# # Software pipeline of the two-layer graph kernel moved one graph further ahead: reassigned PSUM banks, new step order on the tensor, scalar and vector engines, interleaved vector work

A Trainium2 kernel in raw Bass, reviewed for correctness before it was run.

## The reference

~~~python
import numpy as np
import jax
import jax.numpy as jnp
def _softmax(x, axis=-1):
    return jax.nn.softmax(x, axis=axis)
def _gelu(x):
    return jax.nn.gelu(x, approximate=True)
def _silu(x):
    return jax.nn.silu(x)
def _sigmoid(x):
    return jax.nn.sigmoid(x)
def _layernorm(x, axis=-1, eps=1e-05):
    m = jnp.mean(x, axis=axis, keepdims=True)
    v = jnp.var(x, axis=axis, keepdims=True)
    return (x - m) / jnp.sqrt(v + eps)
def _scatter_add(tgt, idx, src, axis=0):
    return tgt.at[idx].add(src)
def _segment_sum(src, seg, n):
    return jax.ops.segment_sum(src, seg, n)
kernel_name = 'mk_adj_resnorm_d2_adj_r2_476b26'
def setup_inputs(seed: int=0):
    np.random.seed(seed)
    _w = jnp.asarray
    def _rec_inputs():
        import jax
        import jax.numpy as jnp
        _gk = jax.random.key(seed)
        x = -0.0002928 + 1 * jax.random.normal(jax.random.fold_in(_gk, 1), (16, 512, 256), jnp.float32)
        _a = jax.random.bernoulli(jax.random.fold_in(_gk, 2), 0.0078125, (16, 512, 512))
        _a = jnp.logical_or(_a, jnp.swapaxes(_a, -1, -2))
        _a = jnp.logical_or(_a, jnp.eye(512, dtype=bool))
        _af = _a.astype(jnp.float32)
        _af = _af * jax.random.uniform(jax.random.fold_in(_gk, 3), (16, 512, 512), jnp.float32, 0.05, 1)
        adj = _af
        return (x, adj)
    x, adj = _rec_inputs()
    def _L0_gnn_setup():
        import jax, jax.numpy as jnp
        import numpy as np
        B, N, DIN, DOUT, K = (4, 1024, 256, 256, 3)
        key = jax.random.key(seed)
        ks = jax.random.split(key, 8)
        X = jax.random.normal(ks[0], (B, N, DIN), dtype=jnp.float32)
        A = jax.random.uniform(ks[1], (B, N, N), dtype=jnp.float32)
        Wv = jax.random.normal(ks[2], (DIN, DOUT), dtype=jnp.float32) * 0.02
        bv = jax.random.normal(ks[3], (DOUT,), dtype=jnp.float32) * 0.02
        aw = jax.random.normal(ks[4], (2 * DOUT, 1), dtype=jnp.float32) * 0.05
        ab = jax.random.normal(ks[5], (1,), dtype=jnp.float32) * 0.05
        Wk = jax.random.normal(ks[6], (K, DIN, DOUT), dtype=jnp.float32) * 0.02
        bk = jax.random.normal(ks[7], (K, DOUT), dtype=jnp.float32) * 0.02
        return {'X': X, 'A': A, 'Wv': Wv, 'bv': bv, 'aw': aw, 'ab': ab, 'Wk': Wk, 'bk': bk}
    _L0_gnn_all = _L0_gnn_setup()
    _L0_gnn_in = {k: v for k, v in _L0_gnn_all.items() if k in ('Wv', 'bv', 'aw', 'ab', 'Wk', 'bk')}
    del _L0_gnn_all
    def _L1_gnn_setup():
        import jax, jax.numpy as jnp
        import numpy as np
        EPS_LN = 1e-05
        def hypergraph_conv(x, adj, W, b):
            N, C, _ = adj.shape
            H = (adj != 0).astype(x.dtype)
            w = adj.reshape(N, -1)[:, :C]
            xw = jnp.einsum('ncd,hd->nch', x, W)
            Dn = jnp.einsum('nce,ne->nc', H, w)
            Dn = jnp.where(Dn > 0, 1.0 / Dn, 0.0)
            Be = H.sum(axis=1)
            Be = jnp.where(Be > 0, 1.0 / Be, 0.0)
            m = Be[:, :, None] * jnp.einsum('nce,nch->neh', H, xw)
            out = Dn[:, :, None] * jnp.einsum('nce,neh->nch', H, m)
            return out + b
        def layer_norm(x, g, b):
            mu = jnp.mean(x, axis=-1, keepdims=True)
            var = jnp.var(x, axis=-1, keepdims=True)
            return (x - mu) * jax.lax.rsqrt(var + EPS_LN) * g + b
        key = jax.random.key(seed)
        ks = jax.random.split(key, 4)
        N, C, Din, Dh, Dout = (16, 512, 256, 512, 256)
        x = jax.random.normal(ks[0], (N, C, Din), dtype=jnp.float32)
        adj = jax.random.uniform(ks[1], (N, C, C), dtype=jnp.float32, minval=0.1, maxval=1.0)
        W1 = jax.random.normal(ks[2], (Dh, Din), dtype=jnp.float32) * (1.0 / np.sqrt(Din))
        b1 = jnp.zeros((Dh,), dtype=jnp.float32)
        gamma = jnp.ones((Dh,), dtype=jnp.float32)
        beta = jnp.zeros((Dh,), dtype=jnp.float32)
        W2 = jax.random.normal(ks[3], (Dout, Dh), dtype=jnp.float32) * (1.0 / np.sqrt(Dh))
        b2 = jnp.zeros((Dout,), dtype=jnp.float32)
        return {'x': x, 'adj': adj, 'W1': W1, 'b1': b1, 'gamma': gamma, 'beta': beta, 'W2': W2, 'b2': b2}
    _L1_gnn_all = _L1_gnn_setup()
    _L1_gnn_in = {k: v for k, v in _L1_gnn_all.items() if k in ('W1', 'b1', 'gamma', 'beta', 'W2', 'b2')}
    del _L1_gnn_all
    return {'x': x, 'adj': adj, 'L0_gnn_Wv': _L0_gnn_in['Wv'], 'L0_gnn_bv': _L0_gnn_in['bv'], 'L0_gnn_aw': _L0_gnn_in['aw'], 'L0_gnn_ab': _L0_gnn_in['ab'], 'L0_gnn_Wk': _L0_gnn_in['Wk'], 'L0_gnn_bk': _L0_gnn_in['bk'], 'L1_gnn_W1': _L1_gnn_in['W1'], 'L1_gnn_b1': _L1_gnn_in['b1'], 'L1_gnn_gamma': _L1_gnn_in['gamma'], 'L1_gnn_beta': _L1_gnn_in['beta'], 'L1_gnn_W2': _L1_gnn_in['W2'], 'L1_gnn_b2': _L1_gnn_in['b2']}
def reference(x, adj, L0_gnn_Wv, L0_gnn_bv, L0_gnn_aw, L0_gnn_ab, L0_gnn_Wk, L0_gnn_bk, L1_gnn_W1, L1_gnn_b1, L1_gnn_gamma, L1_gnn_beta, L1_gnn_W2, L1_gnn_b2):
    import jax
    import jax.numpy as jnp
    def _L0_gnn_ref(X, A, Wv, bv, aw, ab, Wk, bk):
        import jax, jax.numpy as jnp
        import numpy as np
        B, N, DIN, DOUT, K = (4, 1024, 256, 256, 3)
        d = Wv.shape[1]
        Xw = X @ Wv + bv
        sj = Xw @ aw[:d, 0]
        si = Xw @ aw[d:, 0]
        e = jax.nn.leaky_relu(sj[:, None, :] + si[:, :, None] + ab[0], negative_slope=0.2)
        alpha_matrix = A * jnp.exp(e)
        transition = alpha_matrix / (jnp.sum(alpha_matrix, axis=-1, keepdims=True) + 1e-12)
        H = jnp.zeros(X.shape[:-1] + (d,), dtype=X.dtype)
        Xk = X
        for k in range(Wk.shape[0]):
            H = H + Xk @ Wk[k] + bk[k]
            Xk = jnp.einsum('bij,bjd->bid', transition, Xk)
        return jax.nn.relu(H)
    def _L1_gnn_ref(x, adj, W1, b1, gamma, beta, W2, b2):
        import jax, jax.numpy as jnp
        import numpy as np
        EPS_LN = 1e-05
        def hypergraph_conv(x, adj, W, b):
            N, C, _ = adj.shape
            H = (adj != 0).astype(x.dtype)
            w = adj.reshape(N, -1)[:, :C]
            xw = jnp.einsum('ncd,hd->nch', x, W)
            Dn = jnp.einsum('nce,ne->nc', H, w)
            Dn = jnp.where(Dn > 0, 1.0 / Dn, 0.0)
            Be = H.sum(axis=1)
            Be = jnp.where(Be > 0, 1.0 / Be, 0.0)
            m = Be[:, :, None] * jnp.einsum('nce,nch->neh', H, xw)
            out = Dn[:, :, None] * jnp.einsum('nce,neh->nch', H, m)
            return out + b
        def layer_norm(x, g, b):
            mu = jnp.mean(x, axis=-1, keepdims=True)
            var = jnp.var(x, axis=-1, keepdims=True)
            return (x - mu) * jax.lax.rsqrt(var + EPS_LN) * g + b
        h = jax.nn.relu(hypergraph_conv(x, adj, W1, b1))
        h = layer_norm(h, gamma, beta)
        y = hypergraph_conv(h, adj, W2, b2)
        return y + x
    x = _layernorm(x + _L0_gnn_ref(x, adj, L0_gnn_Wv, L0_gnn_bv, L0_gnn_aw, L0_gnn_ab, L0_gnn_Wk, L0_gnn_bk), axis=-1)
    x = _layernorm(x + _L1_gnn_ref(x, adj, L1_gnn_W1, L1_gnn_b1, L1_gnn_gamma, L1_gnn_beta, L1_gnn_W2, L1_gnn_b2), axis=-1)
    return x
_drawn_inputs = setup_inputs
def setup_inputs(seed=0):
    import zlib
    import numpy as np
    out = dict(_drawn_inputs(seed))
    spreads = {'L1_gnn_b1': (0.0, 0.1),
     'L1_gnn_gamma': (1.0, 0.2),
     'L1_gnn_beta': (0.0, 0.1),
     'L1_gnn_b2': (0.0, 0.1)}
    factors = {'L0_gnn_Wv': 3.674, 'L0_gnn_bv': 22.336, 'L0_gnn_aw': 3.733}
    for name, (base, spread) in spreads.items():
        noise = np.random.default_rng([zlib.crc32(name.encode()), seed]).standard_normal(out[name].shape)
        drawn = base * np.exp(spread * noise) if base else spread * noise
        out[name] = jnp.asarray(drawn.astype(out[name].dtype))
    for name, factor in factors.items():
        out[name] = (out[name] * factor).astype(out[name].dtype)
    return out
~~~

## The kernel before

This version passed the check below.

Parts that the change does not touch are left out, as marked.

~~~python
from contextlib import ExitStack
import concourse.bass as bass
from concourse import mybir
P = 128
F32 = mybir.dt.float32
F32R = mybir.dt.float32r
ALU = mybir.AluOpType
ACT = mybir.ActivationFunctionType
AX_X = mybir.AxisListType.X
DMA = 16
class Count:
    def __init__(self, sem, per, unit=1):
        self.sem, self.per, self.unit = sem, per, unit
    def value(self, n, k):
        return (n * self.per + k) * self.unit
class Graph:
    def __init__(self, n, parity):
        self.n, self.parity = n, parity
def wait(engine, count, n, k):
    value = count.value(n, k)
    if isinstance(value, int) and value <= 0:
        return
    engine.wait_ge(count.sem, value)
def gnn_resnorm(nc, x, adj, Wv, bv, aw, ab, Wk, bk, W1, b1, gamma, beta, W2, b2, out):
    G, N, D = x.shape
    HID = W1.shape[0]
    NB, DB, HB = N // P, D // P, HID // P
    EPS = 1e-5
    NEG = 0.2
    DA = D + 2
    LN_STEPS = 2 * NB + 2
    assert N == 512 and HID == 512 and D == 256 and G % 2 == 0
    with ExitStack() as ctx:
        def sb(name, shape, dt=F32):
            return ctx.enter_context(nc.sbuf_tensor(name, shape, dt))
        def sem(name):
            return ctx.enter_context(nc.semaphore(name))
# ... lines 38 to 86 left out
        hw_lo = ut_lo[:, :, :].rearrange("p d (a c) -> p (d a) c", c=D)
        y = hw
        stats2, moments2 = sb("stats2", [P, NB, 6]), sb("moments2", [P, NB, 2])
        var2, rstd2 = sb("var2", [P, NB]), sb("rstd2", [P, NB])
        pb = [ctx.enter_context(nc.psum_tensor(f"pb{i}", [P, 512], F32)) for i in range(4)]
        pc = [ctx.enter_context(nc.psum_tensor(f"pc{i}", [P, 512], F32)) for i in range(4)]
        bank_xt = [pb[0], pb[1]]
        bank_a = [pb[2], pb[3], pb[0], pb[1]]
        bank_si = pb[2]
        bank_l0 = [pb[3], pb[0], pb[1], pb[2]]
        M_ORDER = (2, 3, 0, 1)
        bank_l1 = [pc[2], pc[3], pc[0], pc[1]]
        ident_done = sem("ident_done")
        score_in, wk_in, w1_in, w2_in, rows_in = (
            sem(s) for s in ("score_in", "wk_in", "w1_in", "w2_in", "rows_in"))
        set_dve = sem("set_dve")
        set_act = sem("set_act")
        set_pe = sem("set_pe")
        set_pool = sem("set_pool")
# ... lines 106 to 153 left out
        bv_f = h[:, 2, 0:D]
        ab_f = h[:, 2, D:D + 1]
        gamma_f = h[:, 3, :]
        beta_f = x1[:, 0:2, :].rearrange("p a c -> p (a c)")
        bk_f = x1_b2[0][:, 0:3, :]
        bw_rep = si_rep[:, 0:2, :]
        def f32(ap):
            return ap.bitcast(F32)
        block = ctx.enter_context(nc.Block())
        def all_graphs(engine, pair):
            pair(None, Graph(0, 0))
            pair(Graph(0, 0), Graph(1, 1))
            with engine.Fori(0, (G - 2) // 2) as i:
                pair(Graph(i * 2 + 1, 1), Graph(i * 2 + 2, 0))
                pair(Graph(i * 2 + 2, 0), Graph(i * 2 + 3, 1))
            pair(Graph(G - 1, (G - 1) % 2), None)
        @block.sync
        def _(sp):
            def across(row):
                return row.partition_broadcast(P)
            sp.dma_start(wv_f, Wv.rearrange("(k p) c -> p k c", p=P)).then_inc(score_in, DMA)
            sp.dma_start(aw_f, across(aw.rearrange("a b -> (a b)"))).then_inc(score_in, DMA)
            sp.dma_start(bv_f, across(bv)).then_inc(score_in, DMA)
            sp.dma_start(ab_f, across(ab)).then_inc(score_in, DMA)
            def load_x(n, parity):
                sp.dma_start(x_in[parity][:, :, :],
                             x[bass.ds(n, 1), :, :].rearrange("g (r p) c -> p (g r) c", p=P)
                             ).then_inc(x_loaded.sem, DMA)
            def load_adj(n):
                sp.dma_start(adj_in[:, :, :],
                             adj[bass.ds(n, 1), :, :].rearrange("g (r p) c -> p (g r) c", p=P)
                             ).then_inc(adj_loaded.sem, DMA)
                sp.dma_start(w_row[:, :], adj[bass.ds(n, 1), 0:1, :].rearrange("g a c -> (g a c)")
                             .partition_broadcast(P)).then_inc(w_loaded.sem, DMA)
# ... lines 188 to 208 left out
            def store(g):
                wait(sp, out_done, g.n, NB)
                sp.dma_start(out[bass.ds(g.n, 1), :, :].rearrange("g (r p) c -> p (g r) c", p=P),
                             y[:, :, :]).then_inc(stored.sem, DMA)
            def pair(second, first, more=True):
                adj_of(first)
                if more:
# ... lines 216 to 227 left out
        def _(pe):
            def product(bank, terms, signal, width=None):
                for t, (left, right) in enumerate(terms):
                    last = nc.tensor.matmul(bank[:, 0:right.shape[-1]], left, right,
                                            start=(t == 0), stop=(t == len(terms) - 1))
                last.then_inc(signal, 1)
            def transposes(bank, blocks, signal):
                for t, block_in in enumerate(blocks):
                    last = nc.tensor.transpose(bank[:, t * P:(t + 1) * P], block_in, ident[:, :])
                last.then_inc(signal, 1)
            def cols(ap, k, b):
                return ap[:, k, b * P:(b + 1) * P]
            def transpose_x(g):
                xs = x_in[g.parity]
                wait(pe, x_loaded, g.n, 1)
                for k in range(DB):
                    wait(pe, hop2_read, g.n - 1, 2 + k)
                    transposes(bank_xt[k], [cols(xs, r, k) for r in range(NB)], xt_ps.sem)
            def project_a(g):
                wait(pe, xt_hi_done, g.n, DB)
                wait(pe, xt_lo_done, g.n, DB)
                for r in range(NB):
                    if r == 0:
                        wait(pe, hop2_read, g.n - 1, NB)
                    product(bank_a[r], [(cols(a, k, r), b[:, k, :]) for k in range(DB)
                                        for a, b in ((xt_hi, wa_hi), (xt_hi, wa_lo), (xt_lo, wa_hi))],
                            proj_a.sem)
            def transpose_si(g):
                wait(pe, si_rep_done, g.n, 1)
                wait(pe, y2_lo_done, g.n, 1)
                transposes(bank_si, [si_rep[:, r, :] for r in range(NB)], si_ps.sem)
            def transpose_adj(g):
                wait(pe, adj_loaded, g.n, 1)
                for j in range(NB):
                    if j < NB - 1:
                        wait(pe, y2_lo_done, g.n, j + 2)
                        wait(pe, scores_done, g.n, j + 2)
                    else:
                        wait(pe, si_rows, g.n, 2)
                    transposes(bank_l0[j], [cols(adj_in, r, j) for r in range(NB)], adj_t.sem)
            def project_b(g):
                for r in range(NB):
                    wait(pe, alpha_done, g.n, r + 1)
                    product(bank_l0[r], [(cols(a, k, r), b[:, k, :]) for k in range(DB)
                                         for a, b in ((xt_hi, wb_hi), (xt_hi, wb_lo), (xt_lo, wb_hi))],
                            proj_b.sem)
            def hop_one(g):
                wait(pe, al_hi_done, g.n, NB)
                wait(pe, al_lo_done, g.n, NB)
                for r in range(NB):
                    wait(pe, y10_done, g.n, r + 1)
                    product(bank_l0[r], [(cols(a, j, r), b[:, j, :]) for j in range(NB)
                                         for a, b in ((al_hi, y2_hi), (al_hi, y2_lo), (al_lo, y2_hi))],
                            hop1.sem)
            def hop_two(g, *rows):
                wait(pe, v_hi_done, g.n, 2)
                wait(pe, v_lo_done, g.n, 2)
                for r in rows:
                    product(bank_l0[r], [(cols(a, j, r), b[:, j, :]) for j in range(NB)
                                         for a, b in ((al_hi, v_hi), (al_hi, v_lo), (al_lo, v_hi))],
                            hop2.sem)
            def edges_of_x(g):
                wait(pe, inc_done, g.n, 1)
                wait(pe, x1_hi_done, g.n, 2)
                wait(pe, x1_lo_done, g.n, 2)
                for t, e in enumerate(M_ORDER):
                    wait(pe, y_done, g.n - 1, t + 1)
                    product(pc[e], [(cols(inc, c, e), b[:, c, :]) for c in range(NB) for b in (x1_hi, x1_lo)],
                            m_ps.sem)
            def nodes_of_m(g):
                wait(pe, m_hi_done, g.n, NB)
                wait(pe, m_lo_done, g.n, NB)
# ... lines 300 to 310 left out
            def transpose_h(g):
                wait(pe, h_done, g.n, NB)
                for k in range(HB):
                    wait(pe, z_done, g.n, k + 1)
                    transposes(bank_l1[k], [cols(h, c, k) for c in range(NB)], ht_ps.sem)
            def hidden_out(g):
                wait(pe, ht_hi_done, g.n, HB)
                wait(pe, ht_lo_done, g.n, HB)
                for c in range(NB):
                    product(bank_l1[c], [(cols(a, k, c), b[:, k, :]) for k in range(HB)
                                         for a, b in ((ht_hi, w2c_hi), (ht_hi, w2c_lo), (ht_lo, w2c_hi))],
                            hw_ps.sem)
            def edges_of_hw(g):
                wait(pe, hw_hi_done, g.n, NB)
                wait(pe, hw_lo_done, g.n, NB)
                for e in range(NB):
                    product(bank_l1[e], [(cols(inc, c, e), b[:, c, :]) for c in range(NB) for b in (hw_hi, hw_lo)],
                            m2_ps.sem)
            def nodes_of_m2(g):
                wait(pe, m2_hi_done, g.n, NB)
                wait(pe, m2_lo_done, g.n, NB)
# ... lines 332 to 339 left out
            for b in range(2):
                for t in range(4):
                    k, o = 2 * b + t // 2, t % 2
                    last = nc.tensor.transpose(pc[2 + b][:, t * P:(t + 1) * P], w2_g[:, o, k * P:(k + 1) * P],
                                               ident[:, :])
                last.then_inc(set_pe, 1)
            transposes(pb[2], [bw_rep[:, o, :] for o in range(DB)], set_pe)
            pe.wait_ge(set_dve, SET_END)
            pe.wait_ge(set_act, SET_ACT_END)
            def pair(second, first):
                for step, g, *rows in ((transpose_x, first), (edges_of_x, second), (project_a, first),
                                (nodes_of_m, second), (transpose_si, first), (transpose_adj, first),
                                (hidden, second), (project_b, first), (transpose_h, second),
                                (hop_one, first), (hidden_out, second), (hop_two, first, 0, 1),
                                (edges_of_hw, second), (hop_two, first, 2, 3), (nodes_of_m2, second)):
                    if g is not None:
                        step(g, *rows)
            all_graphs(pe, pair)
        @block.scalar
        def _(act):
            def copy(dst, src, signal, scale=1.0):
                nc.scalar.activation(dst, src, ACT.Copy, scale=scale).then_inc(signal, 1)
            def x_hi(g):
                for k in range(DB):
                    wait(act, xt_ps, g.n, k + 1)
                    copy(xt_hi[:, k, :], bank_xt[k][:, :], xt_hi_done.sem)
            def proj_a_hi(g):
                for r in range(NB):
                    wait(act, proj_a, g.n, r + 1)
                    copy(y2_hi[:, r, 0:D], bank_a[r][:, 0:D], y2_hi_done.sem)
            def score_rows(g):
                wait(act, si_ps, g.n, 1)
                wait(act, lrelu_done, g.n - 1, NB)
                copy(si_row[:, :], bank_si[:, :], si_rows.sem)
                copy(si_row2[:, :], bank_si[:, :], si_rows.sem, scale=NEG)
            def exps(g):
                for j in range(NB):
                    wait(act, lrelu_done, g.n, j + 1)
                    nc.scalar.activation(alpha[:, j, :], alpha[:, j, :], ACT.Exp,
                                         bias=score2[:, j:j + 1]).then_inc(exp_done.sem, 1)
            def alpha_hi(g):
                for j in range(NB):
                    wait(act, alpha_done, g.n, j + 1)
                    copy(al_hi[:, j, :], alpha[:, j, :], al_hi_done.sem)
            def proj_b_out(g):
                for r in range(NB):
                    wait(act, proj_b, g.n, r + 1)
                    if r == 0:
                        wait(act, x1_done, g.n - 1, NB)
                    copy(y10[:, r, :], bank_l0[r][:, :], y10_done.sem)
            def v_part_hi(g):
                for s in range(2):
                    wait(act, v_done, g.n, 2 * s + 2)
                    copy(v_hi[:, 2 * s:2 * s + 2, :], y10[:, 2 * s:2 * s + 2, 0:D], v_hi_done.sem)
            def x1_part_hi(g):
                wait(act, m_ps, g.n - 1, NB)
                for s in range(2):
                    wait(act, x1_done, g.n, 2 * s + 2)
                    copy(x1_hi[:, 2 * s:2 * s + 2, 0:D], x1[:, 2 * s:2 * s + 2, :], x1_hi_done.sem)
                wait(act, y_done, g.n - 2, NB)
                copy(x1_b2[g.parity][:, :, :], x1[:, :, :], x1_twice.sem, scale=2.0)
            def m_part_hi(g):
                for t, e in enumerate(M_ORDER):
                    wait(act, be_done, g.n, 2 * t + 2)
                    copy(m_hi[:, e, :], pc[e][:, 0:D], m_hi_done.sem, scale=be[:, e:e + 1])
            def ut_part_hi(g):
                for d in range(DB):
                    wait(act, ut_ps, g.n, d + 1)
                    copy(ut_hi[:, d, :], pc[d][:, :], ut_hi_done.sem)
            def relu_h(g):
                for c in range(NB):
                    wait(act, z_done, g.n, c + 1)
                    nc.scalar.activation(h[:, c, :], h[:, c, :], ACT.Relu).then_inc(h_done.sem, 1)
            def ht_part_hi(g):
                for k in range(HB):
                    wait(act, ht_ps, g.n, k + 1)
                    copy(ht_hi[:, k, :], bank_l1[k][:, :], ht_hi_done.sem)
            def hw_part_hi(g):
                for c in range(NB):
                    wait(act, hw_done, g.n, c + 1)
                    copy(hw_hi[:, c, :], hw[:, c, :], hw_hi_done.sem)
            def m2_part_hi(g):
                for e in range(NB):
                    wait(act, m2_ps, g.n, e + 1)
                    copy(m_hi[:, e, :], bank_l1[e][:, 0:D], m2_hi_done.sem, scale=be[:, e:e + 1])
            act.wait_ge(set_dve, SET_SCORE)
            act.wait_ge(wk_in, 3 * DMA)
            copy(wa_hi[:, :, :], wa_f, set_act)
            copy(wb_hi[:, :, :], wb_f, set_act)
            for d in range(DB):
                act.wait_ge(set_pe, d + 1)
                copy(w1t_hi[:, d, :], pc[d][:, :], set_act)
            for b in range(2):
                act.wait_ge(set_pe, DB + b + 1)
                copy(w2c_hi[:, 2 * b:2 * b + 2, :], pc[2 + b][:, :].rearrange("p (k c) -> p k c", c=D), set_act)
            act.wait_ge(set_pe, DB + 3)
            copy(bw_row[:, :], pb[2][:, 0:D], set_act)
            def pair(second, first):
                for step, g, *rows in ((x_hi, first), (m_part_hi, second), (proj_a_hi, first), (ut_part_hi, second),
                                (score_rows, first), (exps, first), (alpha_hi, first), (relu_h, second),
                                (proj_b_out, first), (ht_part_hi, second), (v_part_hi, first),
                                (hw_part_hi, second), (m2_part_hi, second), (x1_part_hi, first)):
                    if g is not None:
                        step(g, *rows)
            all_graphs(act, pair)
        @block.vector
        def _(dve):
            def lo_of(dst, src, hi, signal):
                nc.vector.tensor_tensor(dst, src, f32(hi), ALU.subtract).then_inc(signal, 1)
            def x_lo(g):
                for k in range(DB):
                    wait(dve, xt_hi_done, g.n, k + 1)
                    lo_of(xt_lo[:, k, :], bank_xt[k][:, :], xt_hi[:, k, :], xt_lo_done.sem)
            def proj_a_lo(g):
                for r in range(NB):
                    wait(dve, y2_hi_done, g.n, r + 1)
                    nc.vector.tensor_tensor(scores[:, r, :], bank_a[r][:, D:DA], score_const[:, :],
                                            ALU.add).then_inc(scores_done.sem, 1)
                    lo_of(y2_lo[:, r, :], bank_a[r][:, 0:D], y2_hi[:, r, 0:D], y2_lo_done.sem)
                wait(dve, scores_done, g.n, NB)
                nc.vector.tensor_copy(si_rep[:, :, :], scores[:, :, 1:2].to_broadcast([P, NB, P])
                                      ).then_inc(si_rep_done.sem, 1)
                nc.vector.tensor_scalar(score8[:, :], scores[:, :, 0], 1.0 - NEG, None, ALU.mult
                                        ).then_inc(score_cols.sem, 1)
                nc.vector.tensor_scalar(score2[:, :], scores[:, :, 0], NEG, None, ALU.mult
                                        ).then_inc(score_cols.sem, 1)
            def lrelu(g):
                wait(dve, si_rows, g.n, 2)
                wait(dve, score_cols, g.n, 2)
                for j in range(NB):
                    if j == 0:
                        wait(dve, al_lo_done, g.n - 1, NB)
                    nc.vector.scalar_tensor_tensor(alpha[:, j, :], si_row[:, :], score8[:, j:j + 1],
                                                   si_row2[:, :], ALU.add, ALU.max).then_inc(lrelu_done.sem, 1)
            def incidence_t(g):
                for j in range(NB):
                    wait(dve, adj_t, g.n, j + 1)
                    nc.vector.tensor_scalar(inc_t[g.parity][:, j, :], bank_l0[j][:, :], 0.0, None,
                                            ALU.not_equal).then_inc(inc_t_done.sem, 1)
            def alphas(g):
                for j in range(NB):
                    wait(dve, exp_done, g.n, j + 1)
                    nc.vector.tensor_tensor(alpha[:, j, :], bank_l0[j][:, :], alpha[:, j, :],
                                            ALU.mult).then_inc(alpha_done.sem, 1)
            def first_hop(g):
                for r in range(NB):
                    wait(dve, hop1, g.n, r + 1)
                    nc.vector.tensor_scalar(rowsum[:, r:r + 1], bank_l0[r][:, D:D + 1], 1e-12, None,
                                            ALU.add).then_inc(rowinv_done.sem, 1)
                    wait(dve, rowinv_done, g.n, 2 * r + 1)
                    nc.vector.reciprocal(rowinv[:, r:r + 1], rowsum[:, r:r + 1]).then_inc(rowinv_done.sem, 1)
                    wait(dve, rowinv_done, g.n, 2 * r + 2)
                    nc.vector.scalar_tensor_tensor(y10[:, r, 0:D], bank_l0[r][:, 0:D], rowinv[:, r:r + 1],
                                                   y10[:, r, 0:D], ALU.mult, ALU.add).then_inc(v_done.sem, 1)
            def second_hop(g, *rows):
                wait(dve, bias_done, g.n, 1)
                for r in rows:
                    wait(dve, hop2, g.n, r + 1)
                    nc.vector.scalar_tensor_tensor(y10[:, r, D:2 * D], bank_l0[r][:, 0:D], rowinv[:, r:r + 1],
                                                   y10[:, r, D:2 * D], ALU.mult, ALU.add
                                                   ).then_inc(hop2_read.sem, 1)
                    wait(dve, hop2_read, g.n, r + 1)
                    nc.vector.scalar_tensor_tensor(y10[:, r, D:2 * D], y10[:, r, D:2 * D], 0.0,
                                                   x_in[g.parity][:, r, :], ALU.max, ALU.add
                                                   ).then_inc(res_done.sem, 1)
                    moments(g, y10[:, r, D:2 * D], res_done, stats0, moments0, var0, ln0, r)
            def moments(g, src, made, stats, mean_var, var, ln, r):
# ... lines 507 to 512 left out
                if r == NB - 1:
                    wait(dve, ln, g.n, 2 * NB - 1)
                    nc.vector.tensor_scalar(var[:, 0:r], mean_var[:, 0:r, 1], EPS, None,
                                            ALU.add).then_inc(ln.sem, 1)
                    nc.vector.bn_aggr(mean_var[:, r, :], stats[:, r, :]).then_inc(ln.sem, 1)
                    wait(dve, ln, g.n, 2 * NB + 1)
                    nc.vector.tensor_scalar(var[:, r:r + 1], mean_var[:, r, 1:2], EPS, None,
                                            ALU.add).then_inc(ln.sem, 1)
            def normalise(g, dst, src, mean_var, rstd, done):
                for r in range(NB):
                    nc.vector.tensor_scalar(dst(r), src(r), mean_var[:, r, 0:1], rstd[:, r:r + 1],
                                            ALU.subtract, ALU.mult).then_inc(done.sem, 1)
            def x1_out(g):
                wait(dve, rstd0_done, g.n, 1)
                wait(dve, x1_twice, g.n - 1, 1)
                normalise(g, lambda r: x1[:, r, :], lambda r: y10[:, r, D:2 * D], moments0, rstd0, x1_done)
            def x1_part_lo(g, s):
                wait(dve, x1_hi_done, g.n, s + 1)
                lo_of(x1_lo[:, 2 * s:2 * s + 2, :], x1[:, 2 * s:2 * s + 2, :],
                      x1_hi[:, 2 * s:2 * s + 2, 0:D], x1_lo_done.sem)
            def incidence(g):
                wait(dve, m2_ps, g.n - 1, NB)
                wait(dve, adj_loaded, g.n, 1)
                nc.vector.tensor_scalar(inc[:, :, :], adj_in[:, :, :], 0.0, None,
                                        ALU.not_equal).then_inc(inc_done.sem, 1)
            def node_degrees(g):
                wait(dve, w_loaded, g.n, 1)
                total, no_edge, safe, inverse = (deg[:, i, :] for i in range(4))
                for r in range(NB):
                    if r:
                        wait(dve, dn_sum, g.n, r)
                    nc.vector.scalar_tensor_tensor(masked[:, :], adj_in[:, r, :], 0.0, w_row[:, :],
                                                   ALU.not_equal, ALU.mult,
                                                   accum_out=total[:, r:r + 1]).then_inc(dn_sum.sem, 1)
                wait(dve, dn_sum, g.n, NB)
                nc.vector.tensor_scalar(no_edge, total, 0.0, None, ALU.is_le).then_inc(dn_step.sem, 1)
                wait(dve, dn_step, g.n, 1)
                nc.vector.scalar_tensor_tensor(safe, total, 0.0, no_edge, ALU.max, ALU.add
                                               ).then_inc(dn_step.sem, 1)
                wait(dve, dn_step, g.n, 2)
                nc.vector.reciprocal(inverse, safe).then_inc(dn_step.sem, 1)
                wait(dve, dn_step, g.n, 3)
                nc.vector.tensor_tensor(safe, no_edge, inverse, ALU.mult).then_inc(dn_step.sem, 1)
                wait(dve, dn_step, g.n, 4)
                nc.vector.tensor_tensor(dn[g.parity][:, :], inverse, safe, ALU.subtract
                                        ).then_inc(dn_step.sem, 1)
            def m_part_lo(g):
                def inverse(t):
                    e = M_ORDER[t]
# ... lines 562 to 568 left out
                    wait(dve, m_hi_done, g.n, t + 1)
                    nc.vector.scalar_tensor_tensor(m_lo[:, e, :], pc[e][:, 0:D], be[:, e:e + 1],
                                                   f32(m_hi[:, e, :]), ALU.mult, ALU.subtract
                                                   ).then_inc(m_lo_done.sem, 1)
                for t in range(NB):
                    inverse(t)
                    if t:
                        part(t - 1)
                part(NB - 1)
            def ut_part_lo(g):
                for d in range(DB):
                    wait(dve, ut_hi_done, g.n, d + 1)
                    lo_of(ut_lo[:, d, :], pc[d][:, :], ut_hi[:, d, :], ut_lo_done.sem)
            def z_out(g):
                wait(dve, dn_step, g.n, 5)
                for c in range(NB):
                    wait(dve, z_ps, g.n, c + 1)
                    nc.vector.scalar_tensor_tensor(h[:, c, :], bank_l1[c][:, :], dn[g.parity][:, c:c + 1],
                                                   b1_row[:, :], ALU.mult, ALU.add).then_inc(z_done.sem, 1)
            def h_moments(g):
                for c in range(NB):
                    moments(g, h[:, c, :], h_done, stats1, moments1, var1, ln1, c)
            def ht_part_lo(g):
                for k in range(HB):
                    wait(dve, ht_hi_done, g.n, k + 1)
                    lo_of(ht_lo[:, k, :], bank_l1[k][:, :], ht_hi[:, k, :], ht_lo_done.sem)
            def hw_out(g):
                wait(dve, rstd1_done, g.n, 1)
                wait(dve, stored, g.n - 1, 1)
                for c in range(NB):
                    wait(dve, hw_ps, g.n, c + 1)
                    nc.vector.scalar_tensor_tensor(hw[:, c, :], bank_l1[c][:, 0:D], rstd1[:, c:c + 1],
                                                   bw_row[:, :], ALU.mult, ALU.add).then_inc(hw_done.sem, 1)
            def m2_part_lo(g):
                for e in range(NB):
                    wait(dve, m2_hi_done, g.n, e + 1)
                    nc.vector.scalar_tensor_tensor(m_lo[:, e, :], bank_l1[e][:, 0:D], be[:, e:e + 1],
                                                   f32(m_hi[:, e, :]), ALU.mult, ALU.subtract
                                                   ).then_inc(m2_lo_done.sem, 1)
            def y_out(g, c):
                wait(dve, x1_b2_done, g.n, 1)
                wait(dve, y_ps, g.n, c + 1)
                nc.vector.scalar_tensor_tensor(y[:, c, :], bank_l1[c][:, 0:D], dn[g.parity][:, c:c + 1],
                                               x1_b2[g.parity][:, c, :], ALU.mult, ALU.add
                                               ).then_inc(y_done.sem, 1)
            def y_moments(g):
                for c in range(NB):
                    moments(g, y[:, c, :], y_done, stats2, moments2, var2, ln2, c)
            def result(g):
                wait(dve, rstd2_done, g.n, 1)
                normalise(g, lambda r: y[:, r, :], lambda r: y[:, r, :], moments2, rstd2, out_done)
            steps = [0]
            def then(instruction, wait_for_it=False):
                steps[0] += 1
                instruction.then_inc(set_dve, 1)
                if wait_for_it:
                    dve.wait_ge(set_dve, steps[0])
            def dot(dst, a, b):
                then(nc.vector.scalar_tensor_tensor(masked[:, 0:a.shape[-1]], a, 1.0, b, ALU.mult, ALU.mult,
# ... lines 628 to 661 left out
            for b in range(2):
                dve.wait_ge(set_act, 5 + b)
                then(nc.vector.tensor_tensor(w2c_lo[:, 2 * b:2 * b + 2, :],
                                             pc[2 + b][:, :].rearrange("p (k c) -> p k c", c=D),
                                             f32(w2c_hi[:, 2 * b:2 * b + 2, :]), ALU.subtract))
            dve.wait_ge(rows_in, 3 * DMA)
            then(nc.vector.tensor_tensor(bk_row[:, :], bk_f[:, 0, :], bk_f[:, 1, :], ALU.add), True)
            then(nc.vector.tensor_tensor(bk_row[:, :], bk_row[:, :], bk_f[:, 2, :], ALU.add), True)
            assert steps[0] == SET_END
            def pair(second, first):
                for step, g, *rows in (
                        (x_lo, first), (m_part_lo, second), (proj_a_lo, first), (ut_part_lo, second),
                        (node_degrees, first), (lrelu, first), (incidence_t, first), (alphas, first),
                        (z_out, second), (h_moments, second), (ht_part_lo, second),
                        (first_hop, first), (hw_out, second),
                        (second_hop, first, 0, 1), (m2_part_lo, second), (incidence, first),
                        (second_hop, first, 2, 3), (y_out, second, 0), (x1_out, first),
                        (y_out, second, 1), (x1_part_lo, first, 0), (y_out, second, 2),
                        (x1_part_lo, first, 1), (y_out, second, 3), (y_moments, second), (result, second)):
                    if g is not None:
                        step(g, *rows)
            all_graphs(dve, pair)
        @block.gpsimd
        def _(pool):
            def alpha_lo(g):
                for j in range(NB):
                    wait(pool, al_hi_done, g.n, j + 1)
                    if j == 0:
                        wait(pool, hop2, g.n - 1, NB)
                    nc.gpsimd.tensor_tensor(al_lo[:, j, :], alpha[:, j, :], f32(al_hi[:, j, :]),
                                            ALU.subtract).then_inc(al_lo_done.sem, 1)
            def v_part_lo(g):
                for s in range(2):
                    wait(pool, v_hi_done, g.n, s + 1)
                    nc.gpsimd.tensor_tensor(v_lo[:, 2 * s:2 * s + 2, :], y10[:, 2 * s:2 * s + 2, 0:D],
                                            f32(v_hi[:, 2 * s:2 * s + 2, :]), ALU.subtract
                                            ).then_inc(v_lo_done.sem, 1)
            def hw_part_lo(g):
                for c in range(NB):
                    wait(pool, hw_hi_done, g.n, c + 1)
                    nc.gpsimd.tensor_tensor(hw_lo[:, c, :], hw[:, c, :], f32(hw_hi[:, c, :]), ALU.subtract
                                            ).then_inc(hw_lo_done.sem, 1)
            def add_bias(g):
                wait(pool, y10_done, g.n, NB)
                nc.gpsimd.tensor_tensor(y10[:, :, D:2 * D], y10[:, :, D:2 * D],
                                        bk_row[:, :].rearrange("p (a c) -> p a c", a=1)
                                        .to_broadcast([P, NB, D]), ALU.add).then_inc(bias_done.sem, 1)
            def inverse_root(g, dst, var, ln, done):
                wait(pool, ln, g.n, LN_STEPS)
                nc.gpsimd.tensor_tensor(dst[:, :], var[:, :], minus_half[:, :], ALU.pow).then_inc(done.sem, 1)
            def root0(g):
                inverse_root(g, rstd0, var0, ln0, rstd0_done)
            def root1(g):
                inverse_root(g, rstd1, var1, ln1, rstd1_done)
            def root2(g):
                inverse_root(g, rstd2, var2, ln2, rstd2_done)
            def add_b2(g):
                wait(pool, x1_twice, g.n, 1)
                nc.gpsimd.tensor_tensor(x1_b2[g.parity][:, :, :], x1_b2[g.parity][:, :, :],
                                        b2_row[:, :].rearrange("p (a c) -> p a c", a=1)
                                        .to_broadcast([P, NB, D]), ALU.add).then_inc(x1_b2_done.sem, 1)
            nc.gpsimd.memset(ident[:, :], 0.0).then_inc(ident_done, 1)
            pool.wait_ge(ident_done, 1)
            nc.gpsimd.affine_select(out=ident[:, :], in_=ident[:, :], compare_op=ALU.not_equal, fill=1.0,
                                    base=0, pattern=[[-1, P]], channel_multiplier=1).then_inc(ident_done, 1)
            pool.wait_ge(set_dve, SET_END)
            def pair(second, first):
                for step, g, *rows in ((alpha_lo, first), (root1, second), (add_bias, first), (v_part_lo, first),
                                      (hw_part_lo, second), (root0, first),
                                (add_b2, first), (root2, second)):
                    if g is not None:
                        step(g, *rows)
            all_graphs(pool, pair)
SET_SCORE = 5 + 6 + 2
SET_BW = SET_SCORE + 2 + 1 + 6
SET_END = SET_BW + 6 + 2
SET_ACT_END = 7
_INS = ["x", "adj", "L0_gnn_Wv", "L0_gnn_bv", "L0_gnn_aw", "L0_gnn_ab", "L0_gnn_Wk", "L0_gnn_bk",
        "L1_gnn_W1", "L1_gnn_b1", "L1_gnn_gamma", "L1_gnn_beta", "L1_gnn_W2", "L1_gnn_b2"]
_OUT = ((16, 512, 256), "float32")
def kernel(**inputs):
    import numpy as _np
# ... lines 744 to 748 left out
    for name in _INS:
        a = _np.ascontiguousarray(inputs[name])
        arrays[f"in_{name}"] = a
        args.append(nc.dram_tensor(f"in_{name}", a.shape, _mybir.dt.from_np(a.dtype), kind="ExternalInput").ap())
    shape, dtype = _OUT
    args.append(nc.dram_tensor("out_0", shape, _mybir.dt.from_np(_np.dtype(dtype)), kind="ExternalOutput").ap())
# ... lines 755 to 757 left out
~~~

## The change

The change starts the next graph's x transpose and first projection at the end of the current round, so that the tensor engine has work while the second layer's last products are evacuated. Each round now handles three graphs, `second`, `first` and `after`. The PSUM banks of the first layer are reassigned (`bank_adj`, `bank_l0 = pb`) so that each bank is free as early as possible, with waits derived from the bank order. Vector and scalar steps are split into blocks and interleaved, and the node degrees move later into the gaps between the `hw_out` pieces.

~~~diff
--- before.py
+++ after.py
@@ -92,9 +92,10 @@
         pc = [ctx.enter_context(nc.psum_tensor(f"pc{i}", [P, 512], F32)) for i in range(4)]
         bank_xt = [pb[0], pb[1]]
         bank_a = [pb[2], pb[3], pb[0], pb[1]]
         bank_si = pb[2]
-        bank_l0 = [pb[3], pb[0], pb[1], pb[2]]
+        bank_adj = [pb[0], pb[1], pb[3], pb[2]]
+        bank_l0 = pb
         M_ORDER = (2, 3, 0, 1)
         bank_l1 = [pc[2], pc[3], pc[0], pc[1]]
         ident_done = sem("ident_done")
         score_in, wk_in, w1_in, w2_in, rows_in = (
@@ -159,15 +160,22 @@
         bw_rep = si_rep[:, 0:2, :]
         def f32(ap):
             return ap.bitcast(F32)
         block = ctx.enter_context(nc.Block())
-        def all_graphs(engine, pair):
-            pair(None, Graph(0, 0))
-            pair(Graph(0, 0), Graph(1, 1))
-            with engine.Fori(0, (G - 2) // 2) as i:
-                pair(Graph(i * 2 + 1, 1), Graph(i * 2 + 2, 0))
-                pair(Graph(i * 2 + 2, 0), Graph(i * 2 + 3, 1))
-            pair(Graph(G - 1, (G - 1) % 2), None)
+        def all_graphs(engine, steps):
+            def run(second, first, after):
+                for step, g, *rest in steps(second, first, after):
+                    if g is not None:
+                        step(g, *rest)
+            run(None, None, Graph(0, 0))
+            run(None, Graph(0, 0), Graph(1, 1))
+            run(Graph(0, 0), Graph(1, 1), Graph(2, 0))
+            with engine.Fori(0, (G - 4) // 2) as i:
+                run(Graph(i * 2 + 1, 1), Graph(i * 2 + 2, 0), Graph(i * 2 + 3, 1))
+                run(Graph(i * 2 + 2, 0), Graph(i * 2 + 3, 1), Graph(i * 2 + 4, 0))
+            run(Graph(G - 3, 1), Graph(G - 2, 0), Graph(G - 1, 1))
+            run(Graph(G - 2, 0), Graph(G - 1, 1), None)
+            run(Graph(G - 1, 1), None, None)
         @block.sync
         def _(sp):
             def across(row):
                 return row.partition_broadcast(P)
@@ -240,35 +248,35 @@
             def transpose_x(g):
                 xs = x_in[g.parity]
                 wait(pe, x_loaded, g.n, 1)
                 for k in range(DB):
-                    wait(pe, hop2_read, g.n - 1, 2 + k)
+                    wait(pe, hop2_read, g.n - 1, 1 + k)
                     transposes(bank_xt[k], [cols(xs, r, k) for r in range(NB)], xt_ps.sem)
             def project_a(g):
                 wait(pe, xt_hi_done, g.n, DB)
                 wait(pe, xt_lo_done, g.n, DB)
                 for r in range(NB):
-                    if r == 0:
-                        wait(pe, hop2_read, g.n - 1, NB)
+                    if r < 2:
+                        wait(pe, hop2_read, g.n - 1, 3 + r)
                     product(bank_a[r], [(cols(a, k, r), b[:, k, :]) for k in range(DB)
                                         for a, b in ((xt_hi, wa_hi), (xt_hi, wa_lo), (xt_lo, wa_hi))],
                             proj_a.sem)
             def transpose_si(g):
                 wait(pe, si_rep_done, g.n, 1)
                 wait(pe, y2_lo_done, g.n, 1)
                 transposes(bank_si, [si_rep[:, r, :] for r in range(NB)], si_ps.sem)
-            def transpose_adj(g):
+            def transpose_adj(g, *blocks):
                 wait(pe, adj_loaded, g.n, 1)
-                for j in range(NB):
+                for j in blocks:
                     if j < NB - 1:
-                        wait(pe, y2_lo_done, g.n, j + 2)
-                        wait(pe, scores_done, g.n, j + 2)
+                        wait(pe, y2_lo_done, g.n, bank_a.index(bank_adj[j]) + 1)
+                        wait(pe, scores_done, g.n, bank_a.index(bank_adj[j]) + 1)
                     else:
                         wait(pe, si_rows, g.n, 2)
-                    transposes(bank_l0[j], [cols(adj_in, r, j) for r in range(NB)], adj_t.sem)
+                    transposes(bank_adj[j], [cols(adj_in, r, j) for r in range(NB)], adj_t.sem)
             def project_b(g):
                 for r in range(NB):
-                    wait(pe, alpha_done, g.n, r + 1)
+                    wait(pe, alpha_done, g.n, bank_adj.index(bank_l0[r]) + 1)
                     product(bank_l0[r], [(cols(a, k, r), b[:, k, :]) for k in range(DB)
                                          for a, b in ((xt_hi, wb_hi), (xt_hi, wb_lo), (xt_lo, wb_hi))],
                             proj_b.sem)
             def hop_one(g):
@@ -345,17 +353,15 @@
                 last.then_inc(set_pe, 1)
             transposes(pb[2], [bw_rep[:, o, :] for o in range(DB)], set_pe)
             pe.wait_ge(set_dve, SET_END)
             pe.wait_ge(set_act, SET_ACT_END)
-            def pair(second, first):
-                for step, g, *rows in ((transpose_x, first), (edges_of_x, second), (project_a, first),
-                                (nodes_of_m, second), (transpose_si, first), (transpose_adj, first),
-                                (hidden, second), (project_b, first), (transpose_h, second),
-                                (hop_one, first), (hidden_out, second), (hop_two, first, 0, 1),
-                                (edges_of_hw, second), (hop_two, first, 2, 3), (nodes_of_m2, second)):
-                    if g is not None:
-                        step(g, *rows)
-            all_graphs(pe, pair)
+            def steps(second, first, after):
+                return ((edges_of_x, second), (transpose_si, first), (transpose_adj, first, 0, 1),
+                        (nodes_of_m, second), (transpose_adj, first, 2, 3), (hidden, second),
+                        (project_b, first), (transpose_h, second), (hop_one, first), (hidden_out, second),
+                        (hop_two, first, 0, 1), (edges_of_hw, second), (hop_two, first, 2, 3),
+                        (transpose_x, after), (nodes_of_m2, second), (project_a, after))
+            all_graphs(pe, steps)
         @block.scalar
         def _(act):
             def copy(dst, src, signal, scale=1.0):
                 nc.scalar.activation(dst, src, ACT.Copy, scale=scale).then_inc(signal, 1)
@@ -371,10 +377,10 @@
                 wait(act, si_ps, g.n, 1)
                 wait(act, lrelu_done, g.n - 1, NB)
                 copy(si_row[:, :], bank_si[:, :], si_rows.sem)
                 copy(si_row2[:, :], bank_si[:, :], si_rows.sem, scale=NEG)
-            def exps(g):
-                for j in range(NB):
+            def exps(g, *blocks):
+                for j in blocks:
                     wait(act, lrelu_done, g.n, j + 1)
                     nc.scalar.activation(alpha[:, j, :], alpha[:, j, :], ACT.Exp,
                                          bias=score2[:, j:j + 1]).then_inc(exp_done.sem, 1)
             def alpha_hi(g):
@@ -433,24 +439,22 @@
                 act.wait_ge(set_pe, DB + b + 1)
                 copy(w2c_hi[:, 2 * b:2 * b + 2, :], pc[2 + b][:, :].rearrange("p (k c) -> p k c", c=D), set_act)
             act.wait_ge(set_pe, DB + 3)
             copy(bw_row[:, :], pb[2][:, 0:D], set_act)
-            def pair(second, first):
-                for step, g, *rows in ((x_hi, first), (m_part_hi, second), (proj_a_hi, first), (ut_part_hi, second),
-                                (score_rows, first), (exps, first), (alpha_hi, first), (relu_h, second),
-                                (proj_b_out, first), (ht_part_hi, second), (v_part_hi, first),
-                                (hw_part_hi, second), (m2_part_hi, second), (x1_part_hi, first)):
-                    if g is not None:
-                        step(g, *rows)
-            all_graphs(act, pair)
+            def steps(second, first, after):
+                return ((m_part_hi, second), (score_rows, first), (exps, first, 0, 1), (ut_part_hi, second),
+                        (exps, first, 2, 3), (alpha_hi, first), (relu_h, second),
+                        (proj_b_out, first), (ht_part_hi, second), (v_part_hi, first),
+                        (hw_part_hi, second), (m2_part_hi, second), (x_hi, after), (x1_part_hi, first),
+                        (proj_a_hi, after))
+            all_graphs(act, steps)
         @block.vector
         def _(dve):
             def lo_of(dst, src, hi, signal):
                 nc.vector.tensor_tensor(dst, src, f32(hi), ALU.subtract).then_inc(signal, 1)
-            def x_lo(g):
-                for k in range(DB):
-                    wait(dve, xt_hi_done, g.n, k + 1)
-                    lo_of(xt_lo[:, k, :], bank_xt[k][:, :], xt_hi[:, k, :], xt_lo_done.sem)
+            def x_lo(g, k):
+                wait(dve, xt_hi_done, g.n, k + 1)
+                lo_of(xt_lo[:, k, :], bank_xt[k][:, :], xt_hi[:, k, :], xt_lo_done.sem)
             def proj_a_lo(g):
                 for r in range(NB):
                     wait(dve, y2_hi_done, g.n, r + 1)
                     nc.vector.tensor_tensor(scores[:, r, :], bank_a[r][:, D:DA], score_const[:, :],
@@ -470,17 +474,17 @@
                     if j == 0:
                         wait(dve, al_lo_done, g.n - 1, NB)
                     nc.vector.scalar_tensor_tensor(alpha[:, j, :], si_row[:, :], score8[:, j:j + 1],
                                                    si_row2[:, :], ALU.add, ALU.max).then_inc(lrelu_done.sem, 1)
-            def incidence_t(g):
-                for j in range(NB):
+            def incidence_t(g, *blocks):
+                for j in blocks:
                     wait(dve, adj_t, g.n, j + 1)
-                    nc.vector.tensor_scalar(inc_t[g.parity][:, j, :], bank_l0[j][:, :], 0.0, None,
+                    nc.vector.tensor_scalar(inc_t[g.parity][:, j, :], bank_adj[j][:, :], 0.0, None,
                                             ALU.not_equal).then_inc(inc_t_done.sem, 1)
             def alphas(g):
                 for j in range(NB):
                     wait(dve, exp_done, g.n, j + 1)
-                    nc.vector.tensor_tensor(alpha[:, j, :], bank_l0[j][:, :], alpha[:, j, :],
+                    nc.vector.tensor_tensor(alpha[:, j, :], bank_adj[j][:, :], alpha[:, j, :],
                                             ALU.mult).then_inc(alpha_done.sem, 1)
             def first_hop(g):
                 for r in range(NB):
                     wait(dve, hop1, g.n, r + 1)
@@ -534,17 +538,17 @@
                 wait(dve, m2_ps, g.n - 1, NB)
                 wait(dve, adj_loaded, g.n, 1)
                 nc.vector.tensor_scalar(inc[:, :, :], adj_in[:, :, :], 0.0, None,
                                         ALU.not_equal).then_inc(inc_done.sem, 1)
-            def node_degrees(g):
+            def degree_sums(g, r):
+                wait(dve, adj_loaded, g.n, 1)
                 wait(dve, w_loaded, g.n, 1)
+                wait(dve, dn_sum, g.n, r)
+                nc.vector.scalar_tensor_tensor(masked[:, :], adj_in[:, r, :], 0.0, w_row[:, :],
+                                               ALU.not_equal, ALU.mult,
+                                               accum_out=deg[:, 0, r:r + 1]).then_inc(dn_sum.sem, 1)
+            def degree_inverses(g):
                 total, no_edge, safe, inverse = (deg[:, i, :] for i in range(4))
-                for r in range(NB):
-                    if r:
-                        wait(dve, dn_sum, g.n, r)
-                    nc.vector.scalar_tensor_tensor(masked[:, :], adj_in[:, r, :], 0.0, w_row[:, :],
-                                                   ALU.not_equal, ALU.mult,
-                                                   accum_out=total[:, r:r + 1]).then_inc(dn_sum.sem, 1)
                 wait(dve, dn_sum, g.n, NB)
                 nc.vector.tensor_scalar(no_edge, total, 0.0, None, ALU.is_le).then_inc(dn_step.sem, 1)
                 wait(dve, dn_step, g.n, 1)
                 nc.vector.scalar_tensor_tensor(safe, total, 0.0, no_edge, ALU.max, ALU.add
@@ -574,12 +578,11 @@
                     inverse(t)
                     if t:
                         part(t - 1)
                 part(NB - 1)
-            def ut_part_lo(g):
-                for d in range(DB):
-                    wait(dve, ut_hi_done, g.n, d + 1)
-                    lo_of(ut_lo[:, d, :], pc[d][:, :], ut_hi[:, d, :], ut_lo_done.sem)
+            def ut_part_lo(g, d):
+                wait(dve, ut_hi_done, g.n, d + 1)
+                lo_of(ut_lo[:, d, :], pc[d][:, :], ut_hi[:, d, :], ut_lo_done.sem)
             def z_out(g):
                 wait(dve, dn_step, g.n, 5)
                 for c in range(NB):
                     wait(dve, z_ps, g.n, c + 1)
@@ -591,15 +594,14 @@
             def ht_part_lo(g):
                 for k in range(HB):
                     wait(dve, ht_hi_done, g.n, k + 1)
                     lo_of(ht_lo[:, k, :], bank_l1[k][:, :], ht_hi[:, k, :], ht_lo_done.sem)
-            def hw_out(g):
+            def hw_out(g, c):
                 wait(dve, rstd1_done, g.n, 1)
                 wait(dve, stored, g.n - 1, 1)
-                for c in range(NB):
-                    wait(dve, hw_ps, g.n, c + 1)
-                    nc.vector.scalar_tensor_tensor(hw[:, c, :], bank_l1[c][:, 0:D], rstd1[:, c:c + 1],
-                                                   bw_row[:, :], ALU.mult, ALU.add).then_inc(hw_done.sem, 1)
+                wait(dve, hw_ps, g.n, c + 1)
+                nc.vector.scalar_tensor_tensor(hw[:, c, :], bank_l1[c][:, 0:D], rstd1[:, c:c + 1],
+                                               bw_row[:, :], ALU.mult, ALU.add).then_inc(hw_done.sem, 1)
             def m2_part_lo(g):
                 for e in range(NB):
                     wait(dve, m2_hi_done, g.n, e + 1)
                     nc.vector.scalar_tensor_tensor(m_lo[:, e, :], bank_l1[e][:, 0:D], be[:, e:e + 1],
@@ -667,21 +669,22 @@
             dve.wait_ge(rows_in, 3 * DMA)
             then(nc.vector.tensor_tensor(bk_row[:, :], bk_f[:, 0, :], bk_f[:, 1, :], ALU.add), True)
             then(nc.vector.tensor_tensor(bk_row[:, :], bk_row[:, :], bk_f[:, 2, :], ALU.add), True)
             assert steps[0] == SET_END
-            def pair(second, first):
-                for step, g, *rows in (
-                        (x_lo, first), (m_part_lo, second), (proj_a_lo, first), (ut_part_lo, second),
-                        (node_degrees, first), (lrelu, first), (incidence_t, first), (alphas, first),
-                        (z_out, second), (h_moments, second), (ht_part_lo, second),
-                        (first_hop, first), (hw_out, second),
+            def steps(second, first, after):
+                return ((proj_a_lo, first), (m_part_lo, second), (lrelu, first),
+                        (ut_part_lo, second, 0), (incidence_t, first, 0), (ut_part_lo, second, 1),
+                        (incidence_t, first, 1, 2, 3), (alphas, first), (z_out, second),
+                        (h_moments, second), (ht_part_lo, second), (first_hop, first),
+                        (hw_out, second, 0), (degree_sums, first, 0), (hw_out, second, 1),
+                        (degree_sums, first, 1), (hw_out, second, 2), (degree_sums, first, 2),
+                        (hw_out, second, 3), (degree_sums, first, 3), (degree_inverses, first),
                         (second_hop, first, 0, 1), (m2_part_lo, second), (incidence, first),
-                        (second_hop, first, 2, 3), (y_out, second, 0), (x1_out, first),
-                        (y_out, second, 1), (x1_part_lo, first, 0), (y_out, second, 2),
-                        (x1_part_lo, first, 1), (y_out, second, 3), (y_moments, second), (result, second)):
-                    if g is not None:
-                        step(g, *rows)
-            all_graphs(dve, pair)
+                        (second_hop, first, 2, 3), (x_lo, after, 0), (x1_out, first), (x_lo, after, 1),
+                        (y_out, second, 0), (x1_part_lo, first, 0), (y_out, second, 1),
+                        (x1_part_lo, first, 1), (y_out, second, 2), (y_out, second, 3),
+                        (y_moments, second), (result, second))
+            all_graphs(dve, steps)
         @block.gpsimd
         def _(pool):
             def alpha_lo(g):
                 for j in range(NB):
@@ -724,15 +727,12 @@
             pool.wait_ge(ident_done, 1)
             nc.gpsimd.affine_select(out=ident[:, :], in_=ident[:, :], compare_op=ALU.not_equal, fill=1.0,
                                     base=0, pattern=[[-1, P]], channel_multiplier=1).then_inc(ident_done, 1)
             pool.wait_ge(set_dve, SET_END)
-            def pair(second, first):
-                for step, g, *rows in ((alpha_lo, first), (root1, second), (add_bias, first), (v_part_lo, first),
-                                      (hw_part_lo, second), (root0, first),
-                                (add_b2, first), (root2, second)):
-                    if g is not None:
-                        step(g, *rows)
-            all_graphs(pool, pair)
+            def steps(second, first, after):
+                return ((alpha_lo, first), (root1, second), (add_bias, first), (v_part_lo, first),
+                        (hw_part_lo, second), (root0, first), (add_b2, first), (root2, second))
+            all_graphs(pool, steps)
 SET_SCORE = 5 + 6 + 2
 SET_BW = SET_SCORE + 2 + 1 + 6
 SET_END = SET_BW + 6 + 2
 SET_ACT_END = 7
~~~

## The check

The check is the build for the chip, then a run in the instruction-level simulator with its race detector on. The run must end, and the outputs must be finite and agree with the reference within bounds. The ways it can end:

A. it passes
B. a data race: two accesses to the same memory (SBUF, PSUM or DRAM) that nothing orders, a PSUM bank conflict among them
C. a semaphore race: a wait that different increments can meet, or an increment or clear that is not ordered with a wait and can change what the wait sees
D. deadlock or hang: instructions wait on each other for ever, whether the build finds the cycle, the simulator stops, or the run times out
E. NaN or inf turns up in an output or on the way
F. wrong values: finite, but they differ from the reference by more than the check allows
G. a read of memory that was never written or still holds another tile's data, or an access out of bounds
H. the build refuses the kernel: no space, an operand or instruction that the hardware rules do not allow, or a check of the builder such as low-precision accumulation
I. the chip stops the program with an error

## The review, before the run

**PSUM pb banks (highest risk, every bank moved).**
- `hop_two` row r fills pb[r], and `second_hop` reads the rows in order. `transpose_x` writes pb0 and pb1 after `hop2_read` 1 and 2.
- `project_a` writes pb2 and pb3 after counts 3 and 4 (`3 + r`). It writes pb0 and pb1 after both `xt_hi_done` and `xt_lo_done` reach DB. All four match.
- `transpose_si` reuses pb2 after `si_rep_done`, which the vector engine signals after all four `y2_lo` rows.
- `transpose_adj` uses pb0, pb1, pb3, pb2. The index into `bank_a` gives waits 3, 4 and 2, and block 3 waits for both `si_rows` copies.
- `project_b` rows 0 to 3 wait for `alpha_done` 1, 2, 4, 3, the positions of pb0 to pb3 in `bank_adj`. `incidence_t` and `alphas` both read `bank_adj[j]`.
- `hop_one` waits for `y10_done` per row. `hop_two` waits for `v_hi_done` and `v_lo_done`, which imply all `first_hop` reads.
- Where ACT and DVE read the same product in a bank, each low part waits for its high part, and `m_part_hi` waits for `be_done`.

**SBUF now live across the round boundary.**
- `xt_hi` for `after` is written after `xt_ps`. PE issues that transpose after `project_b(first)`, the last reader. `xt_lo` follows `xt_hi_done`.
- `y2_hi` for `after` follows `proj_a`, which PE issues after `hop_one(first)`. The vector read of the old `y2_hi` is covered because `project_a` waits for `xt_lo_done` of `after`.
- `y2_lo`, `scores`, `si_rep`, `score8` and `score2` are rewritten at the next round's start. By then DVE has waited for `si_rows` and `exp_done`.
- `adj_in` and `w_row`: `degree_sums` moved later but still precedes `incidence`, so `inc_done` still closes all vector reads. `incidence_t` has already waited for all `adj_t`. `degree_sums` also gains an `adj_loaded` wait.
- `dn[parity]`: `z_out(second)` needs `dn_step` 5, produced in the previous round. `inc` still waits for `m2_ps`.

**Counts and loop.**
- With G = 16 the loop runs six times and ends at (12, 13, 14). The tail runs (13, 14, 15), (14, 15, None) and (15, None, None). Parities agree.
- Each graph reaches each step once: adj blocks 0,1 then 2,3; exps the same; `incidence_t` 0 then 1,2,3; four `degree_sums`.
- Waits at graph 0 come to zero or less and return early: `hop2_read` for n-1 gives -3 to 0.

**Deadlock, in engine order.**
- `lrelu` needs `score_rows`, which follows `m_part_hi`. That needs `be_done` from `m_part_lo`, issued before `lrelu`.
- `ut_part_hi` sits behind exps 0,1, which need only `lrelu`. `incidence_t` 2,3 needs PE past `nodes_of_m`, whose inputs are ready.
- At the round's end, `x_hi` needs `hop2_read` 2. `x_lo(after, 1)` follows `x1_out`, which needs the pool root. `project_a` needs `x_lo`. `y_out` needs `nodes_of_m2`, issued before `project_a`. No cycle appears.

**Python.** In the vector block `steps` is first the counter list and later a function. Every `then` call and `assert steps[0] == SET_END` run before the rebinding. `list.index` finds the handles by identity.

**Numerics.** The same operations run on the same operands, so the values stay the same.

**Least trust.** The sync engine's own `pair` is unchanged and partly hidden. `transpose_x(after)` now precedes `nodes_of_m2(second)`, so x of `after` must be loaded before `store(second)` blocks. The visible order, `adj_of(first)` and then `if more:`, fits a load of the next x ahead of the store. The `more` argument shows a private loop rather than `all_graphs`. An unseen alias, for example of `x1_hi` with `y2_hi`, would also break. However, the `m_ps` wait in `x1_part_hi` names `edges_of_x` as the previous reader, which fits a separate buffer.

Chances: A 85%, B 5%, C 2%, D 4%, E 0.5%, F 1.5%, G 1%, H 0.9%, I 0.1%.

Forecast: A

## The result

The version passed the check.

## Why

The change moves `transpose_x` and `project_a` for `after` into the end of the round and renumbers the first layer's PSUM banks. It holds because each bank's new owner waits for the old owner's last reader, and each engine's new order still lets those waits be met.

**Banks from `hop_two` to the next graph.** With `bank_l0 = pb`, row r of `hop_two` sits in pb[r], and `second_hop` signals `hop2_read` once per row read. `wait(pe, hop2_read, g.n - 1, 1 + k)` frees pb0 and pb1 at counts 1 and 2. `wait(pe, hop2_read, g.n - 1, 3 + r)` frees pb2 and pb3 at 3 and 4. Rows 2 and 3 of `project_a` use pb0 and pb1 again, after `xt_hi_done` and `xt_lo_done` have reached DB.

**Adjacency banks.** `bank_adj` is pb0, pb1, pb3, pb2. `bank_a.index(bank_adj[j]) + 1` gives 3, 4 and 2 for blocks 0 to 2, and block 3 waits for both `si_rows` copies. The old `j + 2` would have asked for two rows before block 0, while pb0 held row 2. That wait is too weak by itself, but `transpose_si` stands ahead of it in the tensor engine's queue and already waits for `si_rep_done`, which the vector engine signals after all four rows.

**Projection banks.** `wait(pe, alpha_done, g.n, bank_adj.index(bank_l0[r]) + 1)` gives 1, 2, 4, 3. The old `r + 1` would have let row 2 write pb2 after three `alphas`, while the fourth still reads pb2. Both points are worked out from the code, not run.

**Buffers live across the round boundary.**
- `xt_hi` is rewritten after `xt_ps`, whose transposes follow `project_b(first)` in the tensor engine's order. `xt_lo` follows `xt_hi_done`.
- `y2_hi` is rewritten after `proj_a`, which follows `hop_one(first)`. `project_a` also waits for `xt_lo_done`, which the vector engine signals after its own read of `y2_hi`.
- `y2_lo` is rewritten only after the vector engine has waited for all four `hop1` increments in `first_hop`.
- `si_rep` and `score2` are covered by the waits on `si_rows` and `exp_done`.

**Degrees.** `degree_sums` still precedes `incidence` for the same graph, so `inc_done` still comes after every vector read of `adj_in` and `w_row`. `z_out(second)` uses a `dn` finished one round earlier. The sums must not slide past `incidence` if the hidden reload is gated by `inc_done` alone.

**Trips.** With G = 16 the loop makes six trips and ends with graphs (12, 13, 14). The tail runs (13, 14, 15), (14, 15, None) and (15, None, None). Each graph is `after`, `first` and `second` once each, and the block lists cover each index once.

**Progress at the round's end.** On the tensor engine `transpose_x(after)` stands before `nodes_of_m2(second)`. On the vector engine `x_lo(after, 0)` stands before `x1_out(first)`, and `y_out(second, 0)` comes later. `transpose_x` needs `x_loaded` and two `hop2_read` increments; the increments come from earlier vector steps. Had the sync engine queued that x load behind `store(second)`, there would be a cycle: `store` waits for `out_done`, which needs `nodes_of_m2`, which stands behind `transpose_x`. The run ended, so the hidden order does not close it.

**Not settled.** The sync engine's waits other than the one in `store`, the `per` of each `Count` and most SBUF allocations are left out above. The pass shows that no alias or reload there conflicted in the checked run, but not which line prevents it. No speed was shown.

## On a chip

No run on a chip is shown. The PSUM page says that two engines on one bank and quadrant at once raise an error and can give wrong data; the visible waits put completion increments between such accesses, so the code gives no reason to expect one. The DMA page warns that two transfers in flight on one semaphore can satisfy a wait early, and whether loads on `x_loaded` can overlap depends on lines left out.

## The review in hindsight

The forecast was right. The step that decided it was turning the new bank lists into numbers: 3, 4, 2 for `transpose_adj` and 1, 2, 4, 3 for `project_b`, checked against what each bank last held. The engine-by-engine order then showed no cycle among the visible queues, and the review correctly put its least trust in the sync engine's partly hidden order.

One reason given does not carry its claim. The review lists `y2_lo` with the buffers that are safe because "DVE has waited for `si_rows` and `exp_done`". The last reader of `y2_lo` is `hop_one(first)`, which runs after both of those signals. What protects it is `wait(dve, hop1, g.n, r + 1)` in `first_hop`, which the vector engine passes before the next round. The conclusion holds, but the named waits would not have caught a race there.

## What to carry to other kernels

When banks are renumbered, recompute every wait that used to be a simple function of the loop index: list what each bank last held and at which count its last reader signals. When work moves across a round boundary, name the last reader on each engine of each buffer that now lives longer and check that the signal waited for comes after that reader, not merely somewhere in the same round. For a step moved earlier in one engine's queue, follow what it needs through every other queue, the DMA issuer's included.
